# A change to a kernel

A Trainium2 kernel in Tile. Each change is traced through the code before it is run; then its result is given, and at the end why.

## The inputs

From the reference program:

~~~python
kernel_name = 'mk_gnn_preln_d2_gnn_r8_570a43'
~~~

The reference program's inputs, by name, type and shape:

~~~text
x: float32 [6250, 160]
src: int32 [100000]
dst: int32 [100000]
edge_attr_16: float32 [100000, 16]
edge_attr_4: float32 [100000, 4]
node_vec1: float32 [6250, 1]
L0_gnn_wm000: float32 [64, 1, 64]
L0_gnn_wm011: float32 [64, 1, 32]
L0_gnn_wm101: float32 [32, 1, 32]
L0_gnn_wm110: float32 [32, 1, 64]
L0_gnn_lm0: float32 [64, 64]
L0_gnn_lm1: float32 [32, 32]
L0_gnn_wu000: float32 [64, 64, 64]
L0_gnn_wu011: float32 [64, 32, 32]
L0_gnn_wu101: float32 [32, 64, 32]
L0_gnn_wu110: float32 [32, 32, 64]
L0_gnn_lu0: float32 [64, 64]
L0_gnn_lu1: float32 [32, 32]
L1_gnn_W_ss: float32 [64, 64]
L1_gnn_W_sv: float32 [64, 32]
L1_gnn_W_vs: float32 [32, 32]
L1_gnn_W_vv: float32 [32, 64]
L1_gnn_W_rad: float32 [160, 16]
L1_gnn_b_rad: float32 [160]
L1_gnn_L_s: float32 [64, 64]
L1_gnn_L_v: float32 [32, 32]
~~~

## The kernel

This version passes the check below. Parts that the changes do not touch are left out, as marked.

~~~python
import itertools
import math
from contextlib import ExitStack, nullcontext
import numpy as np
import concourse.bass as bass
import concourse.tile as tile
from concourse import mybir
from concourse.ap import dram_disjoint_views
from concourse.masks import make_identity
from concourse._compat import with_exitstack
F32 = mybir.dt.float32
I32 = mybir.dt.int32
# ... lines 13 to 15 left out
OP = mybir.AluOpType
PSUM = bass.MemoryType.PSUM
DRAM = bass.MemoryType.DRAM
P = 128
M0, M1 = 64, 32
V = 3 * M1
F = M0 + V
NT = 3
GB = 6
NTAB = 4
AHEAD = 3
WT = 12
BW = 25
WP = 2
NBIN = 256
CAP = 512
DW = 24
GN = 500
GP = 512
NV = 16
CW = 4
EPS = 1e-5
def pad_row(n):
    return n + P
@with_exitstack
def gnn_kernel(ctx: ExitStack, tc: tile.TileContext, a: dict, out: bass.AP):
    nc = tc.nc
    x = a["x"]
    N = x.shape[0]
    ET = a["src"].shape[1]
    E = ET * P
    T1W = F + M1 + 3 * M0
    oC1, oS1, oB1 = 0, M1, M1 + F
    ROWS = -(-(N + P + 1) // P) * P
    const = ctx.enter_context(tc.tile_pool(name="const", bufs=1))
    dram = ctx.enter_context(tc.tile_pool(name="dram", bufs=1, space=DRAM))
    T1 = dram.tile([ROWS, T1W], F32, name="T1")
    T0 = dram.tile([N + DW, 5 * F], F32, name="T0s")
# ... lines 54 to 59 stand in the diff
    agg = [dram.tile([ROWS, F], F32, name=f"wagg{j}") for j in range(2)]
    ident = const.tile([P, P], F32, name="ident")
    make_identity(nc, ident)
    zero = const.tile([P, 644], F32, name="zero")
    nc.gpsimd.memset(zero, 0.0)
    def weight(pool, name, scales=()):
        src = a[name]
        t = pool.tile(list(src.shape), F32, name="w_" + name)
        nc.scalar.dma_start(t, src)
        for lo, hi, s in scales:
            nc.vector.tensor_scalar_mul(t[:, lo:hi], t[:, lo:hi], s)
        return t
    i3, i2 = 1.0 / math.sqrt(3.0), 1.0 / math.sqrt(2.0)
    c96, c8, c32 = 1.0 / math.sqrt(96.0), 1.0 / 8.0, 1.0 / math.sqrt(32.0)
    def index(pool, n):
        t = pool.tile([P, ET], I32, name=n + "_i")
        nc.sync.dma_start(t, a[n])
        return t
# ... lines 78 to 81 left out
    def iota(name, pattern, base, step, dtype=F32, pool=const):
        t = pool.tile([P] + [c for _, c in pattern], dtype, name=name)
# ... lines 84 to 87 left out
    NB = N // BW
    assert NB * BW == N and NB <= NBIN and ET % WP == 0 and GN % (4 * BW) == 0
# ... lines 90 to 101 left out
    def check(cp, cpp):
# ... lines 103 to 113 left out
        nc.vector.tensor_single_scalar(r2, r, float(BW), op=OP.is_ge)
# ... lines 115 to 120 left out
        ones = []
# ... lines 122 to 180 left out
        nc.vector.scalar_tensor_tensor(bad, dst_f, float(N), bad, op0=OP.is_lt, op1=OP.mult)
# ... lines 182 to 189 left out
        one = cp.tile([P, 1], F32, name="one")
        nc.gpsimd.memset(one, 1.0)
        fp = cpp.tile([1, 3], F32, name="fp", tag="small")
        nc.tensor.matmul(fp, one, tot, start=True, stop=True)
# ... lines 194 to 198 left out
    def norm_relu(pool, xt, dst, bl):
        nb, most = len(bl), bl[0][1]
        mv = pool.tile([P, 4, 2], F32, name="mv")
        st = pool.tile([P, 4, 6], F32, name="st")
        if bl[-1][1] < most:
            nc.gpsimd.memset(mv[:, nb - 1], 0.0)
        for b, (_, rows) in enumerate(bl):
            nc.vector.bn_stats(st[:rows, b], xt[:rows, b])
            nc.vector.bn_aggr(mv[:rows, b], st[:rows, b])
        sd = pool.tile([P, 4], F32, name="sd")
        nc.vector.tensor_scalar_add(sd[:most, :nb], mv[:most, :nb, 1], EPS)
        nc.scalar.activation(sd[:most, :nb], sd[:most, :nb], AF.Sqrt)
        rs = pool.tile([P, 4], F32, name="rs")
        nc.vector.reciprocal(rs[:most, :nb], sd[:most, :nb])
        nm = pool.tile([P, 4], F32, name="nm")
        nc.vector.scalar_tensor_tensor(nm[:most, :nb], mv[:most, :nb, 0], -1.0, rs[:most, :nb],
                                       op0=OP.mult, op1=OP.mult)
        for b, (_, rows) in enumerate(bl):
            nc.scalar.activation(dst[:rows, b], xt[:rows, b], AF.Relu,
                                 bias=nm[:rows, b:b + 1], scale=rs[:rows, b:b + 1])
    def transposed(pool, psum, h, bl, lo, hi, name):
        p = psum.tile([P, 4 * P], F32, name="ptr")
        w = hi - lo
        for b, (c, rows) in enumerate(bl):
            nc.tensor.transpose(p[:w, c:c + rows], h[:rows, b, lo:hi], ident[:rows, :rows])
        t = pool.tile([w, 4 * P], F32, name=name)
        n = sum(bl[-1])
        nc.scalar.copy(t[:, :n], p[:w, :n])
        return t
# ... lines 228 to 233 left out
    def transfer(eng, tab, t, r0, n, store=False):
        f = n // P
        for lo, hi, rows in ((0, f, P), (f, f + 1, n - f * P)):
            if hi > lo and rows:
                d = rows_of(tab, r0 + lo * P, (hi - lo) * rows, rows)
                if store:
                    eng.dma_start(d, t[:rows, lo:hi])
                else:
                    eng.dma_start(t[:rows, lo:hi], d)
    def blocks_of(n):
        return [(c, min(P, n - c)) for c in range(0, n, P)]
    groups = [(r0, min(GN, N - r0)) for r0 in range(0, N, GN)]
    def tables(wp, pool, pt, pm):
        for lo in range(0, 5 * F, 400):
            nc.scalar.dma_start(T0[N:N + DW, lo:lo + 400], zero[:DW, :400])
        for lo in range(N, ROWS, P):
            hi = min(lo + P, ROWS)
# ... lines 251 to 260 left out
        starts = list(range(0, N, 4 * P))
        xts = {}
        def load(g):
            xts[g] = pool.tile([P, 4, F], F32, name="xt", bufs=6)
            transfer(nc.sync, x, xts[g], starts[g], min(4 * P, N - starts[g]))
        for g in range(min(5, len(starts))):
            load(g)
        for g, r0 in enumerate(starts):
# ... lines 269 to 271 left out
            bl = blocks_of(n)
            xt = xts.pop(g)
            h = pool.tile([P, 4, F], F32, name="h")
            norm_relu(pool, xt, h, bl)
            xo = pool.tile([P, 4, F], F32, name="xo")
            for b, (_, rows) in enumerate(bl):
                nc.gpsimd.tensor_tensor(xo[:rows, b], xt[:rows, b], h[:rows, b], op=OP.add)
            transfer(nc.gpsimd, xs, xo, r0, n, store=True)
            ps = pt.tile([P, 4 * P], F32, name="ptr")
            pv = pt.tile([P, 4 * P], F32, name="ptr")
            for b, (c, rows) in enumerate(bl):
                nc.tensor.transpose(ps[:M0, c:c + rows], h[:rows, b, 0:M0], ident[:rows, :rows])
                nc.tensor.transpose(pv[:V, c:c + rows], h[:rows, b, M0:F], ident[:rows, :rows])
            s = pool.tile([M0, 4 * P], F32, name="sT")
            v = pool.tile([V, 4 * P], F32, name="vT")
            nc.vector.tensor_copy(s[:, :n], ps[:M0, :n])
            nc.scalar.copy(v[:, :n], pv[:V, :n])
            parts = [pool.tile([M0, 4 * P], BF16, name=f"s{j}") for j in range(3)]
            rest = pool.tile([M0, 4 * P], F32, name="rest")
            nc.scalar.copy(parts[0][:, :n], ps[:M0, :n])
# ... lines 292 to 297 stand in the diff
                    q, c = divmod(r0 + lo, GN)
                    nc.scalar.dma_start(hT[q, 0:M0, c:c + hi - lo], s[:, lo:hi])
# ... lines 300 to 305 stand in the diff
            for b, (c, rows) in enumerate(bl):
                pp = pm.tile([P, 1024], F32, name="pp")
                nc.tensor.matmul(pp[:rows, 0:160], s[:, c:c + rows], s0, start=True, stop=True)
                nc.tensor.matmul(pp[:rows, 512:896], v[:, c:c + rows], v0, start=True, stop=True)
                nc.vector.tensor_copy(tb[:rows, b, 0:2, 0:M0], pp[:rows, 0:128].rearrange("p (j f) -> p j f", j=2))
                nc.scalar.copy(td[:rows, b, 0:3 * 192].rearrange("p (k c) -> p k c", k=3)[:, :, 0:M1],
                               pp[:rows, None, 128:160].to_broadcast([rows, 3, M1]))
                nc.vector.tensor_copy(tb[:rows, b, 2:5, 0:M0],
                                      pp[:rows, 704:896].rearrange("p (j f) -> p j f", j=3))
                nc.scalar.copy(tb[:rows, b, 0:2, M0:F], pp[:rows, 512:704].rearrange("p (j f) -> p j f", j=2))
            transfer(nc.sync, T0, tt[:, :20 * F].rearrange("p (b c) -> p b c", b=4), r0, n, store=True)
        for t in agg:
            clear(t)
    def scatter():
        with ExitStack() as s:
            wp = s.enter_context(tc.tile_pool(name="sw", bufs=1))
            big = s.enter_context(tc.tile_pool(name="sb", bufs=2))
            pool = s.enter_context(tc.tile_pool(name="se", bufs=3))
            deep = s.enter_context(tc.tile_pool(name="sd", bufs=8))
            pc = s.enter_context(tc.tile_pool(name="spc", bufs=4, space=PSUM))
            pm = s.enter_context(tc.tile_pool(name="spm", bufs=2, space=PSUM))
            bins = iota("bins", [[1, NBIN]], 0, 0, pool=wp)
            binb = wp.tile([P, NBIN], F16, name="binb")
            nc.vector.tensor_copy(binb, bins)
            row = iota("row", [[0, 1]], 0, 1, pool=wp)
            upto = wp.tile([P, P], F16, name="upto")
            every = wp.tile([P, P], F16, name="every")
            nc.vector.tensor_scalar(upto, lane, row, None, op0=OP.is_gt)
            nc.gpsimd.memset(every, 1.0)
            lo_i = wp.tile([P, NBIN], I32, name="lo_i")
            hi_i = wp.tile([P, NBIN], I32, name="hi_i")
# ... lines 337 to 346 left out
            G = 2 * WP
            CB = 4 * G
            blk = None
            for t0 in range(0, ET, G):
# ... lines 351 to 358 left out
                pr = pm.tile([P, G, 256], F32, name="pmsg")
                rec = pool.tile([P, G, F + 1], F32, name="rec")
                pos = pool.tile([P, G], F32, name="pos")
                for w in range(t0 // WP, (t0 + nt) // WP):
                    tw = pool.tile([5 * DW, F], F32, name="tw", bufs=6)
                    at = nc.sync.value_load(pair_i[0:1, w:w + 1], min_val=0, max_val=N - 1) \
                        if blk is None else None
                    if blk is not None:
                        with tc.issue_after(blk):
                            at = nc.sync.value_load(pair_i[0:1, w:w + 1], min_val=0, max_val=N - 1)
                    blk = nc.sync.dma_start(tw, T0[bass.ds(at, DW), :].rearrange("n (j f) -> (n j) f", j=5)).ins
                    o = (w * WP % CB) * P
                    d = pool.tile([5 * DW, WP, P], F32, name="d")
                    nc.vector.scalar_tensor_tensor(d.rearrange("p t e -> p (t e)"), dstb[:, o:o + WP * P],
                                                   pairl[:5 * DW, w:w + 1], attb[:, o:o + WP * P],
                                                   op0=OP.is_equal, op1=OP.mult)
                    for i in range(WP):
                        t = w * WP + i
                        j = t - t0
                        hot = deep.tile([P, NBIN], F16, name="hot")
                        nc.vector.tensor_scalar(hot, binb, qb[:, t:t + 1], None, op0=OP.is_equal)
                        rank = pc.tile([P, NBIN], F32, name="rank")
                        nc.tensor.matmul(rank, every, seen, start=True, stop=False)
                        nc.tensor.matmul(rank, upto, hot, start=False, stop=True)
                        before, seen = seen, deep.tile([P, NBIN], F16, name="seen")
                        nc.vector.tensor_tensor(seen, before, hot, op=OP.add)
                        junk = pool.tile([P, NBIN], F32, name="junk")
                        nc.vector.tensor_tensor_reduce(junk, rank, hot, 1.0, 0.0, OP.mult, OP.add,
                                                       accum_out=pos[:, j:j + 1])
                        nc.tensor.matmul(pr[:, j, :F], d[:, i], tw, start=True, stop=True)
                pos_i = pool.tile([P, G], I32, name="pos_i")
                nc.vector.tensor_copy(pos_i[:, :nt], pos[:, :nt])
                nc.vector.tensor_copy(rec[:, :nt, F], src_f[:, t0:t0 + nt])
                nc.scalar.copy(rec[:, :nt, 0:F], pr[:, :nt, 0:F])
                for j in range(nt):
                    nc.gpsimd.indirect_dma_start(
                        out=views[(t0 + j) % NV][:, :], out_offset=bass.IndirectOffsetOnAxis(ap=pos_i[:, j:j + 1], axis=0),
                        in_=rec[:, j], in_offset=None)
    def update():
        with ExitStack() as s:
            wp = s.enter_context(tc.tile_pool(name="uw", bufs=1))
# ... lines 400 to 408 stand in the diff
            def scaled(name, scale):
                t = weight(wp, name)
                nc.vector.tensor_scalar_mul(t, t, scale)
                return t
            w000 = scaled("f000", f0)
            w110 = scaled("f110", f0 * i3)
            w1 = scaled("f1", f1)
            lu0 = scaled("flu0", c8)
            lu1 = scaled("lu1", c32)
            n0 = weight(wp, "fn0", [(0, 32, i3 * c8 * i2), (32, 96, c8 * i2)])
            n1 = weight(wp, "n1", [(0, 288, i3 * c32 * i2)])
            s1 = wp.tile([P, 28 + M1], F32, name="s1")
            nc.gpsimd.memset(s1, 0.0)
# ... lines 422 to 430 stand in the diff
            nc.gpsimd.iota(node, pattern=[[BW, 4], [1, 32]], base=0, channel_multiplier=0,
                           allow_small_or_imprecise_dtypes=True)
# ... lines 433 to 611 stand in the diff
            gat = s.enter_context(tc.tile_pool(name="wgat", bufs=AHEAD + 2))
            pool = s.enter_context(tc.tile_pool(name="we", bufs=3))
            ep = s.enter_context(tc.tile_pool(name="wep", bufs=2))
            once = s.enter_context(tc.tile_pool(name="wonce", bufs=1))
            pg = s.enter_context(tc.tile_pool(name="wpg", bufs=2, space=PSUM))
            pa = s.enter_context(tc.tile_pool(name="wpa", bufs=2, space=PSUM))
            rad = weight(once, "rad")
            attr = edge_attr(once)
            src_i = index(once, "src")
            CH = 22
            got, blocks = {}, {}
            def gather(u):
                t0, nt = tiles[u]
                got[u] = gat.tile([P, NT, T1W], F32, name="wgot")
                for i in range(nt):
                    nc.gpsimd.indirect_dma_start(
                        out=got[u][:, i], out_offset=None, in_=T1[:, :],
                        in_offset=bass.IndirectOffsetOnAxis(ap=src_i[:, t0 + i:t0 + i + 1], axis=0))
# ... lines 630 to 632 left out
            for u, (t0, nt) in enumerate(tiles):
                if u + AHEAD < len(tiles):
                    gather(u + AHEAD)
                w, first = t0 // WT, t0 % WT
                if not first:
                    acc = pa.tile([P, F], F32, name="acc")
                last = min((w + 1) * WT, ET) - 1
                hot = pool.tile([P, NT, P], F32, name="hot")
                nc.vector.tensor_tensor(hot[:, :nt], lane[:, None, :].to_broadcast([P, nt, P]),
                                        rel[:, t0:t0 + nt, None].to_broadcast([P, nt, P]), op=OP.is_equal)
                q, half = t0 // GB, t0 % GB // NT
                k = q // CH
                if k not in blocks:
                    nq = min(CH, a["attr16"].shape[1] - k * CH)
                    blocks[k] = ep.tile([GB * 16 + 1, CH, P], F32, name="wblk")
# ... lines 648 to 679 left out
    def last():
        with tc.tile_pool(name="fw", bufs=1) as wp, tc.tile_pool(name="f", bufs=3) as pool, \
                tc.tile_pool(name="fp1", bufs=2, space=PSUM) as pt, tc.tile_pool(name="fp2", bufs=2, space=PSUM) as pm:
            ls = weight(wp, "ls", [(0, 64, c8)])
            lv = weight(wp, "lv", [(0, 96, c32)])
            for r0 in range(0, N, 4 * P):
                n = min(4 * P, N - r0)
                bl = blocks_of(n)
                ts = []
# ... lines 689 to 695 left out
                sT = transposed(pool, pt, ts[0], bl, 0, M0, "sT")
                vT = transposed(pool, pt, ts[0], bl, M0, F, "vT")
# ... lines 698 to 703 left out
    def general():
        with ExitStack() as gs:
            const = gs.enter_context(tc.tile_pool(name="gconst", bufs=1))
            keep = gs.enter_context(tc.tile_pool(name="gkeep", bufs=1))
            parts(const, keep)
    def parts(const, keep):
        T0W = 2 * F + M1 + 3 * M0
        T1W = F + M1 + 3 * M0
        oC0, oB0 = 2 * F, 2 * F + M1
        oC1, oB1 = F, F + M1
        NB = -(-N // P)
        NG = -(-NB // 4)
        T0 = dram.tile([ROWS, T0W], F32, name="gT0")
        T1 = dram.tile([ROWS, T1W], F32, name="gT1")
# ... lines 718 to 733 left out
        def norm_relu(pool, xt, dst, nb, rows):
            mv = pool.tile([P, 4, 2], F32, name="mv")
            st = pool.tile([P, 4, 6], F32, name="st")
            for b in range(nb):
                nc.vector.bn_stats(st[:rows, b], xt[:rows, b])
                nc.vector.bn_aggr(mv[:rows, b], st[:rows, b])
            sd = pool.tile([P, 4], F32, name="sd")
            nc.vector.tensor_scalar_add(sd[:rows, :nb], mv[:rows, :nb, 1], EPS)
            nc.scalar.activation(sd[:rows, :nb], sd[:rows, :nb], AF.Sqrt)
            rs = pool.tile([P, 4], F32, name="rs")
            nc.vector.reciprocal(rs[:rows, :nb], sd[:rows, :nb])
            nm = pool.tile([P, 4], F32, name="nm")
            nc.vector.scalar_tensor_tensor(nm[:rows, :nb], mv[:rows, :nb, 0], -1.0, rs[:rows, :nb],
                                           op0=OP.mult, op1=OP.mult)
            for b in range(nb):
                nc.scalar.activation(dst[:rows, b], xt[:rows, b], AF.Relu,
                                     bias=nm[:rows, b:b + 1], scale=rs[:rows, b:b + 1])
        def transposed(pool, psum, h, nb, rows, lo, hi, name, eng):
            p = psum.tile([P, 4 * P], F32, name="ptr")
            w = hi - lo
            for b in range(nb):
                nc.tensor.transpose(p[:w, b * rows:(b + 1) * rows], h[:rows, b, lo:hi],
                                    ident[:rows, :rows])
            t = pool.tile([w, 4 * P], F32, name=name)
            if eng == "v":
                nc.vector.tensor_copy(t[:, :nb * rows], p[:w, :nb * rows])
            else:
                nc.scalar.copy(t[:, :nb * rows], p[:w, :nb * rows])
            return t
        pw = const.tile([P, 1], F32, name="pw")
        pw25 = const.tile([P, 1], F32, name="pw25")
        with tc.tile_pool(name="pwp", bufs=1) as pwp:
# ... lines 766 to 772 left out
        groups = []
# ... lines 774 to 786 left out
        with tc.tile_pool(name="a", bufs=2) as pool, tc.tile_pool(name="ap1", bufs=2, space=PSUM) as pt, \
                tc.tile_pool(name="ap2", bufs=2, space=PSUM) as pm:
# ... lines 789 to 796 left out
                tt = pool.tile([P, 4, T0W], F32, name="tt")
# ... lines 798 to 838 left out
                    got[u] = gat.tile([P, NT, W], F32, name="got")
# ... lines 840 to 920 left out
            wp = s.enter_context(tc.tile_pool(name="wp", bufs=1))
            pool = s.enter_context(tc.tile_pool(name="c", bufs=1))
            two = s.enter_context(tc.tile_pool(name="c2", bufs=2))
            prod = s.enter_context(tc.tile_pool(name="prod", bufs=6))
            py = s.enter_context(tc.tile_pool(name="py", bufs=4, space=PSUM))
            pu = s.enter_context(tc.tile_pool(name="pu", bufs=1, space=PSUM))
            pt = s.enter_context(tc.tile_pool(name="pt", bufs=2, space=PSUM))
# ... lines 928 to 942 left out
            pick = wp.tile([V, V, M1], F32, name="pick")
# ... lines 944 to 953 left out
            s1 = wp.tile([P, 92 + V], F32, name="s1")
# ... lines 955 to 972 left out
                    p = pt.tile([P, 4 * P], F32, name="ptr")
# ... lines 974 to 996 left out
                out0 = pu.tile([P, 4 * P], F32, name="out0")
                out1 = pu.tile([V, 4 * P], F32, name="out1")
# ... lines 999 to 1003 left out
                def second():
                    for pr, o, w in queue.pop(0):
                        left[o] -= 1
                        nc.tensor.matmul(outs[o][:, :cols], w, pr[:, :cols], start=False, stop=left[o] == 0)
# ... lines 1008 to 1012 left out
                        pr = prod.tile([P, 4 * P], F32, name="pr")
# ... lines 1014 to 1022 left out
                u0 = pool.tile([M0, 4 * P], F32, name="u0")
                u1 = pool.tile([V, 4 * P], F32, name="u1")
# ... lines 1025 to 1027 left out
            def back(u0, u1, g, r0, n, nb, rows):
                h = hh[g]
                for b in range(nb):
                    c = slice(b * rows, (b + 1) * rows)
                    p = pt.tile([P, 4 * P], F32, name="ptr")
                    nc.tensor.transpose(p[:rows, 0:M0], u0[:, c], ident[:M0, :M0])
                    nc.tensor.transpose(p[:rows, M0:F], u1[:, c], ident[:V, :V])
                    nc.vector.tensor_add(xh[g][:rows, b], xh[g][:rows, b], p[:rows, 0:F])
                norm_relu(pool, xh[g], h, nb, rows)
                sT = transposed(pool, pt, h, nb, rows, 0, M0, "sT", "s")
                vT = transposed(pool, pt, h, nb, rows, M0, F, "vT", "s")
                tt = pool.tile([P, 4, T1W], F32, name="tt")
                for b in range(nb):
                    c = slice(b * rows, (b + 1) * rows)
                    p = pt.tile([P, 4 * P], F32, name="ptr")
                    for lo, lhs, w in ((0, sT, n0[:, 0:64]), (64, vT, n1[:, 0:96]),
                                       (160, sT, n0[:, 64:96]), (192, vT, n1[:, 96:288])):
                        nc.tensor.matmul(p[:rows, lo:lo + w.shape[1]], lhs[:, c], w, start=True, stop=True)
                    nc.scalar.copy(tt[:rows, b], p[:rows, :T1W])
                nc.sync.dma_start(rows_of(T1, r0, n, rows), tt[:rows, :nb])
# ... lines 1048 to 1058 left out
        with tc.tile_pool(name="f", bufs=3) as pool, tc.tile_pool(name="fp1", bufs=2, space=PSUM) as pt, \
# ... lines 1060 to 1074 left out
    with tc.tile_pool(name="aw", bufs=1) as wp, tc.tile_pool(name="a", bufs=2) as pool, \
            tc.tile_pool(name="ap1", bufs=2, space=PSUM) as pt, tc.tile_pool(name="ap2", bufs=2, space=PSUM) as pm:
        with tc.tile_pool(name="chk", bufs=1) as cp, tc.tile_pool(name="chkp", bufs=1, space=PSUM) as cpp:
# ... lines 1078 to 1115 left out
    nq = -(-nt // GB)
# ... lines 1117 to 1137 left out
    lu0 = np.zeros((M0, P), L0["lu0"].dtype)
# ... lines 1139 to 1163 left out
    back = np.empty_like(perm)
    back[perm] = np.arange(F)
    return np.ascontiguousarray(r.results[0]["out"][:, back])
~~~

## The check

Each version is built for the chip and then run in the instruction-level simulator with its race detector on. The run must end, and the outputs must be finite and agree with the reference within bounds. A version can fail by a data race, a semaphore race, a deadlock, NaN or inf, wrong values, a read of memory that it has not written, or a refusal by the build. The simulator fills memory that was never written with NaN and refuses most reads of bytes that still belong to an earlier tile. Tile gives a tile its slot at its first write; tiles of one tag take their slots in the order in which the code first writes them, while other ready work may be reordered; a deadlock over slots is found when the kernel is built.

## Change 1, to the kernel above

~~~diff
--- before.py
+++ after.py
@@ -54,6 +54,7 @@
     NG = -(-N // GN)
     hT = dram.tile([NG, F, GP], F32, name="hT")
     hX = dram.tile([NG, 3, M0, GP], BF16, name="hX")
+    hV = dram.tile([NG, 3, 2 * M1, GP], BF16, name="hV")
     xs = dram.tile([N, F], F32, name="xs")
     hs = dram.tile([N, F], F32, name="hs")
     msgs = dram.tile([E + CAP, F + 1], F32, name="msgs")
@@ -292,6 +293,12 @@
             nc.gpsimd.tensor_tensor(rest[:, :n], s[:, :n], parts[0][:, :n], op=OP.subtract)
             nc.gpsimd.tensor_copy(parts[1][:, :n], rest[:, :n])
             nc.gpsimd.tensor_tensor(parts[2][:, :n], rest[:, :n], parts[1][:, :n], op=OP.subtract)
+            vparts = [pool.tile([2 * M1, 4 * P], BF16, name=f"v{j}") for j in range(3)]
+            vrest = pool.tile([2 * M1, 4 * P], F32, name="vrest")
+            nc.scalar.copy(vparts[0][:, :n], pv[:2 * M1, :n])
+            nc.vector.tensor_tensor(vrest[:, :n], pv[:2 * M1, :n], vparts[0][:, :n], op=OP.subtract)
+            nc.scalar.copy(vparts[1][:, :n], vrest[:, :n])
+            nc.vector.tensor_tensor(vparts[2][:, :n], vrest[:, :n], vparts[1][:, :n], op=OP.subtract)
             cut = min(GN - r0 % GN, n)
             for lo, hi in ((0, cut), (cut, n)):
                 if hi > lo:
@@ -300,6 +307,7 @@
                     nc.scalar.dma_start(hT[q, M0:F, c:c + hi - lo], v[:, lo:hi])
                     for j in range(3):
                         nc.gpsimd.dma_start(hX[q, j, :, c:c + hi - lo], parts[j][:, lo:hi])
+                    nc.gpsimd.dma_start(hV[q, j, :, c:c + hi - lo], vparts[j][:, lo:hi])
             tt = stage[g % 3]
             tb = tt[:, :20 * F].rearrange("p (b j f) -> p b j f", b=4, j=5)
             td = tt[:, 2 * F + M0:2 * F + M0 + 20 * F].rearrange("p (b c) -> p b c", b=4)
@@ -400,9 +408,10 @@
             pool = s.enter_context(tc.tile_pool(name="u", bufs=1))
             two = s.enter_context(tc.tile_pool(name="u2", bufs=2))
             recs = s.enter_context(tc.tile_pool(name="ur", bufs=3))
-            wide = s.enter_context(tc.tile_pool(name="ux", bufs=5))
-            prod = s.enter_context(tc.tile_pool(name="prod", bufs=8))
-            py = s.enter_context(tc.tile_pool(name="py", bufs=4, space=PSUM))
+            wide = s.enter_context(tc.tile_pool(name="ux", bufs=4))
+            prod = s.enter_context(tc.tile_pool(name="prod", bufs=4))
+            pprod = s.enter_context(tc.tile_pool(name="pprod", bufs=3))
+            py = s.enter_context(tc.tile_pool(name="py", bufs=2, space=PSUM))
             pu = s.enter_context(tc.tile_pool(name="pu", bufs=1, space=PSUM))
             pt = s.enter_context(tc.tile_pool(name="pt", bufs=2, space=PSUM))
             f0, f1 = 1.0 / math.sqrt(5120.0), 1.0 / 64.0
@@ -422,9 +431,11 @@
             for i in range(4):
                 nc.gpsimd.memset(s1[32 * i:32 * i + 32, 28 + i:29 + i], 1.0)
             pick = wp.tile([V, M1, M0], BF16, name="pick")
+            pickv = wp.tile([V, M1, M1], BF16, name="pickv")
             for i in range(3):
                 c = slice(M1 * i, M1 * i + M1)
                 nc.vector.tensor_copy(pick[c], ident[c, c, None].to_broadcast([M1, M1, M0]))
+                nc.vector.tensor_copy(pickv[c], ident[c, c, None].to_broadcast([M1, M1, M1]))
             both = wp.tile([P, M0], F32, name="both")
             nc.vector.tensor_add(both, ident[:, 0:M0], ident[:, M0:P])
             node = wp.tile([P, 4, 32], F32, name="node")
@@ -433,179 +444,277 @@
             nc.gpsimd.memset(node[:, :, BW:], -1.0)
             quad = wp.tile([P, 4, BW], F32, name="quad")
             nc.vector.tensor_copy(quad, ident.rearrange("p (b n) -> p b n", b=4)[:, :, 0:BW])
-            def sums(r0, n, into):
-                blocks = []
-                for q in range(0, n // BW, 4):
-                    b0 = r0 // BW + q
-                    nq = min(4, n // BW - q)
-                    rec = recs.tile([P, 4, 4, F + 1], F32, name="urec")
-                    for b in range(nq):
-                        with tc.issue_after(last[-1]) if last else nullcontext():
-                            at = nc.sync.value_load(start_i[0:1, b0 + b:b0 + b + 1], min_val=0, max_val=E)
-                        last.append(nc.sync.dma_start(rec[:, b], msgs[bass.ds(at, CAP), :]
-                                                      .rearrange("(p i) f -> p i f", i=4)).ins)
+            last = []
+            quads = [(g, q) for g, (_, n) in enumerate(groups) for q in range(0, n // BW, 4)]
+            got = {}
+            def fetch(k):
+                if k >= len(quads):
+                    return
+                g, q = quads[k]
+                b0, nq = groups[g][0] // BW + q, min(4, groups[g][1] // BW - q)
+                got[g, q] = recs.tile([P, 4, 4, F + 1], F32, name="urec")
+                for b in range(nq):
+                    with tc.issue_after(last[-1]) if last else nullcontext():
+                        at = nc.sync.value_load(start_i[0:1, b0 + b:b0 + b + 1], min_val=0, max_val=E)
+                    last.append(nc.sync.dma_start(got[g, q][:, b], msgs[bass.ds(at, CAP), :]
+                                                  .rearrange("(p i) f -> p i f", i=4)).ins)
+            def sums(g, a):
+                r0, n = groups[g]
+                qs = [(q, min(4, n // BW - q)) for q in range(0, n // BW, 4)]
+                hots, ags = [], []
+                def ones(q, nq):
                     rl = two.tile([P, 4, 4], F32, name="rl")
-                    nc.vector.tensor_scalar_add(rl[:, :nq], rec[:, :nq, :, F], -float(b0 * BW))
+                    nc.scalar.activation(rl[:, :nq], got[g, q][:, :nq, :, F], AF.Copy, bias=-float(r0 + q * BW))
                     hot = two.tile([P, 4, 4, 32], F32, name="uhot")
                     nc.vector.tensor_tensor(hot[:, :nq], node[:, :nq, None, :].to_broadcast([P, nq, 4, 32]),
                                             rl[:, :nq, :, None].to_broadcast([P, nq, 4, 32]), op=OP.is_equal)
+                    hots.append(hot)
+                ones(*qs[0])
+                yield
+                for j, (q, nq) in enumerate(qs):
                     p = pt.tile([P, 4 * P], F32, name="ptr")
+                    rec, hot = got.pop((g, q)), hots.pop(0)
                     for i in range(4):
                         for b in range(nq):
                             nc.tensor.matmul(p[32 * b:32 * b + 32, :F], hot[:, b, i], rec[:, b, i, 0:F],
                                              start=i == 0, stop=i == 3, tile_position=(0, 32 * b))
-                    ag = pool.tile([P, 4, P], F32, name="ag", bufs=6)
+                    fetch(quads.index((g, q)) + 3)
+                    yield
                     w = 32 * nq
+                    ag = pool.tile([P, 4, P], F32, name="ag", bufs=5)
                     nc.scalar.copy(ag[:w, 0].rearrange("p (i f) -> p i f", i=2),
                                    p[:w, None, 0:M0].to_broadcast([w, 2, M0]))
                     nc.scalar.copy(ag[:w, 1:].rearrange("p k (i f) -> p k i f", i=4),
                                    p[:w, M0:F].rearrange("p (k f) -> p k f", k=3)[:, :, None]
                                    .to_broadcast([w, 3, 4, M1]))
-                    blocks.append((ag, q * BW, nq))
+                    ags.append(ag)
+                    if j + 1 < len(qs):
+                        ones(*qs[j + 1])
                     yield
-                outs = []
-                for j in range(4):
-                    p = pt.tile([P, 4 * P], F32, name="ptr")
-                    for ag, c, nq in blocks:
-                        nc.tensor.matmul(p[:, c:c + nq * BW], ag[:32 * nq, j],
-                                         quad[:32 * nq, :nq].rearrange("p b n -> p (b n)"), start=True, stop=True)
-                    t = two.tile([P, 4 * P], F32, name=f"a{j}")
-                    nc.scalar.copy(t[:, :n], p[:, :n])
-                    outs.append(t)
-                    yield
-                into.append(outs)
+                for j in range(5):
+                    if j:
+                        nc.scalar.copy(a[:, j - 1, :n], p[:, :n])
+                    if j < 4:
+                        p = pt.tile([P, 4 * P], F32, name="ptr")
+                        for ag, (q, nq) in zip(ags, qs):
+                            nc.tensor.matmul(p[:, q * BW:(q + nq) * BW], ag[:32 * nq, j],
+                                             quad[:32 * nq, :nq].rearrange("p b n -> p (b n)"), start=True, stop=True)
+                        yield
             def loads(g, n):
                 x0 = two.tile([M0, 4 * P], F32, name="x0")
                 nc.sync.dma_start(x0[:, :n], hT[g, 0:M0, :n])
-                x1 = two.tile([V, 4 * P], F32, name="x1")
+                x1 = pool.tile([V, 4 * P], F32, name="x1")
                 nc.sync.dma_start(x1[:, :n], hT[g, M0:F, :n])
                 x1k = two.tile([P, 3, 4 * P], F32, name="x1k")
                 for i in range(4):
                     nc.sync.dma_start(x1k[M1 * i:M1 * i + M1, :, :n],
                                       hT[g, M0:F, :n].rearrange("(k v) n -> v k n", k=3))
                 x3 = two.tile([V, 2, 4 * P], BF16, name="x3")
+                v3 = two.tile([V, 2, 4 * P], BF16, name="v3")
                 for i in range(3):
-                    nc.sync.dma_start(x3[M1 * i:M1 * i + M1, :, :n],
-                                      hX[g, i, :, :n].rearrange("(s u) n -> u s n", s=2))
-                return x0, x1, x1k, x3
-            def rows(g, n, lo):
-                t = wide.tile([P, CW, 4 * P], F32, name="xb")
-                for i in range(4):
-                    src = hT[g, lo:lo + CW * 4, :n].rearrange("(c i) n -> i c n", i=4)
-                    (nc.sync if i % 2 else nc.scalar).dma_start(
-                        t[M1 * i:M1 * i + M1, :, :n], src[i:i + 1].to_broadcast([M1, CW, n]))
-                return t
-            def products(g, n, sides, ag, side):
-                x0, x1, x1k, x3 = sides
-                a0, a1k = ag[0], ag[1:]
-                halves = (slice(0, M0), slice(M0, P))
-                out0 = pu.tile([P, 4 * P], F32, name="out0")
-                out1 = pu.tile([V, 4 * P], F32, name="out1")
-                outs = (out0, out1)
-                nc.tensor.matmul(out0[:M0, :n], lu0, x0[:, :n], start=True, stop=False)
-                nc.tensor.matmul(out1[:, :n], lu1, x1[:, :n], start=True, stop=False)
-                rounds = []
-                for c in range(0, 32, 2):
-                    rounds.append([("x", c + i, a0, 0, halves[i], w000[:, c + i]) for i in range(2)])
-                for c in range(0, 24, 2):
-                    rounds.append([("v", c + i, a1k[(c + i) // 8], 0, halves[i], w110[:, (c + i) % 8])
-                                   for i in range(2)])
-                for c in range(8):
-                    rounds.append([("y", c, k, 1, slice(M1 * k, M1 * k + M1), s1[:, 28 - 4 * c:][:, :M1])
-                                   for k in range(3)])
-                left = {}
-                for r in rounds:
-                    for e in r:
-                        left[e[3], e[4].start] = left.get((e[3], e[4].start), 0) + (2 if e[0] == "y" else 1)
-                fresh = {(0, M0)}
-                queue, xb = [], {}
-                def second():
-                    for pr, o, part, w in queue.pop(0):
+                    c = slice(M1 * i, M1 * i + M1)
+                    nc.sync.dma_start(x3[c, :, :n], hX[g, i, :, :n].rearrange("(s u) n -> u s n", s=2))
+                    nc.sync.dma_start(v3[c, :, :n], hV[g, i, :, :n].rearrange("(s u) n -> u s n", s=2))
+                return x0, x1, x1k, x3, v3
+            halves = (slice(0, M0), slice(M0, P))
+            plan = [((t + 0.5) / 16, "x", 2 * t) for t in range(16)] + \
+                   [((t + 0.5) / 6, "v", 2 * t) for t in range(6)] + \
+                   [((t + 0.6) / 6, "g", 12 + 2 * t) for t in range(6)] + \
+                   [((t + 0.4) / 8, "y", t) for t in range(8)]
+            plan = [(kind, c) for _, kind, c in sorted(plan)]
+            class Group:
+                def __init__(self, g):
+                    self.g = g
+                    self.r0, self.n = groups[g]
+                    self.a = two.tile([P, 4, 4 * P], F32, name="a")
+                    self.side = loads(g, self.n)
+                    self.sums = sums(g, self.a)
+                    self.early = {}
+                    self.begun = False
+                def begin(self):
+                    x0, x1 = self.side[:2]
+                    n = self.n
+                    self.begun = True
+                    self.out0 = pu.tile([P, 4 * P], F32, name="out0")
+                    self.out1 = pu.tile([V, 4 * P], F32, name="out1")
+                    nc.tensor.matmul(self.out0[:M0, :n], lu0, x0[:, :n], start=True, stop=False)
+                    nc.tensor.matmul(self.out1[:, :n], lu1, x1[:, :n], start=True, stop=False)
+                    self.left = {(0, 0): 28, (0, M0): 28, (1, 0): 16, (1, M1): 16, (1, 2 * M1): 16}
+                    self.fresh = {(0, M0)}
+                def repeat(self, c):
+                    lo = M0 + 4 * c
+                    xb = self.early[c] = wide.tile([P, 2, 4 * P], F32, name="xb")
+                    for i in range(4):
+                        src = hT[self.g, lo:lo + 8, :self.n].rearrange("(c i) n -> i c n", i=4)
+                        nc.sync.dma_start(xb[M1 * i:M1 * i + M1, :, :self.n],
+                                          src[i:i + 1].to_broadcast([M1, 2, self.n]))
+                def ahead(self, c):
+                    n = self.n
+                    pr = pprod.tile([P, 2, 4 * P], F32, name="ppr")
+                    nc.gpsimd.tensor_tensor(pr[:, :, :n], self.early[c][:, :, :n],
+                                            self.a[:, 1 + c // 8, None, :n].to_broadcast([P, 2, n]), op=OP.mult)
+                    self.early[c] = pr
+                def first(self, kind, c):
+                    n, a = self.n, self.a
+                    x0, x1, x1k, x3, v3 = self.side
+                    if kind == "g":
+                        return [(self.early.pop(c), 0, [(halves[i], w110[:, (c + i) % 8]) for i in range(2)])]
+                    y = py.tile([P, 2, 4 * P], F32, name="y")
+                    if kind == "y":
+                        for i, (half, rhs) in enumerate(zip(halves, (x0[:, :n], a[halves[1], 0, :n]))):
+                            nc.tensor.matmul(y[:, i, :n], w1[half, c], rhs, start=True, stop=True)
+                        res = []
+                        for i, other in enumerate((a[:, 1:, :n], x1k[:, :, :n])):
+                            pr = prod.tile([P, 3, 4 * P], F32, name="pr")
+                            nc.vector.tensor_tensor(pr[:, :, :n], y[:, i, None, :n].to_broadcast([P, 3, n]), other,
+                                                    op=OP.mult)
+                            res.append((pr, 1, [(slice(M1 * k, M1 * k + M1), s1[:, 28 - 4 * c:][:, :M1])
+                                                for k in range(3)]))
+                        return res
+                    for i in range(2):
+                        if kind == "x":
+                            u = 2 * (c + i)
+                            w, rhs = pick[:, u % M1:u % M1 + 2], x3[:, u // M1, :n]
+                        else:
+                            u = 4 * (c + i)
+                            w, rhs = pickv[:, u % M1:u % M1 + 4], v3[:, u // M1, :n]
+                        nc.tensor.matmul(y[:, i, :n], w.rearrange("p i v -> p (i v)"), rhs, start=True, stop=True)
+                    pr = prod.tile([P, 3, 4 * P], F32, name="pr")
+                    j = 0 if kind == "x" else 1 + c // 8
+                    nc.vector.tensor_tensor(pr[:, :2, :n], y[:, :, :n], a[:, j, None, :n].to_broadcast([P, 2, n]),
+                                            op=OP.mult)
+                    ws = (w000[:, c], w000[:, c + 1]) if kind == "x" else (w110[:, c % 8], w110[:, (c + 1) % 8])
+                    return [(pr, 0, list(zip(halves, ws)))]
+                def second(self, pr, o, parts):
+                    out = (self.out0, self.out1)[o]
+                    for i, (part, w) in enumerate(parts):
                         k = o, part.start
-                        left[k] -= 1
-                        nc.tensor.matmul(outs[o][part, :n], w, pr[:, :n], start=k in fresh, stop=left[k] == 0)
-                        fresh.discard(k)
-                def times(one, other):
-                    pr = prod.tile([P, 4 * P], F32, name="pr")
-                    nc.vector.tensor_tensor(pr[:, :n], one, other, op=OP.mult)
-                    return pr
-                def first(w, rhs):
-                    y = py.tile([P, 4 * P], F32, name="y")
-                    nc.tensor.matmul(y[:, :n], w, rhs, start=True, stop=True)
-                    return y[:, :n]
-                for j, r in enumerate(rounds):
-                    made = []
-                    c = r[0][1]
-                    if r[0][0] == "y":
-                        ys = [first(w1[half, c], rhs[half, :n]) for half, rhs in zip(halves, (x0, a0))]
-                        for y, others in zip(ys, (a1k, [x1k[:, k] for k in range(3)])):
-                            made += [(times(y, others[k][:, :n]), o, part, w) for _, _, k, o, part, w in r]
-                    elif r[0][0] == "x":
-                        ys = [first(pick[:, (2 * e[1]) % M1:][:, :2].rearrange("p i v -> p (i v)"),
-                                    x3[:, 2 * e[1] // M1, :n]) for e in r]
-                        made = [(times(y, e[2][:, :n]),) + e[3:] for y, e in zip(ys, r)]
-                    else:
-                        if c % CW == 0:
-                            xb = rows(g, n, M0 + 4 * c)
-                        made = [(times(xb[:, e[1] % CW, :n], e[2][:, :n]),) + e[3:] for e in r]
-                    queue.append(made)
-                    if len(queue) > 3 or r[0][0] == "y" and len(queue) > 1:
-                        second()
-                        if len(queue) > 1 and r[0][0] != "y":
-                            second()
-                    next(side, None)
+                        self.left[k] -= 1
+                        nc.tensor.matmul(out[part, :self.n], w, pr[:, i, :self.n], start=k in self.fresh,
+                                         stop=self.left[k] == 0)
+                        self.fresh.discard(k)
+                def done(self):
+                    return not any(self.left.values())
+                def back(self):
+                    r0, n = self.r0, self.n
+                    bl = blocks_of(n)
+                    nb, most = len(bl), bl[0][1]
+                    u0 = pool.tile([P, 4 * P], F32, name="u0")
+                    u1 = pool.tile([V, 4 * P], F32, name="u1")
+                    nc.scalar.copy(u0[:, :n], self.out0[:, :n])
+                    nc.scalar.copy(u1[:, :n], self.out1[:, :n])
+                    yield
+                    xo = pool.tile([P, 4, F], F32, name="uxo")
+                    transfer(nc.sync, xs, xo, r0, n)
+                    yield
+                    yield
+                    ps = {}
+                    for b in range(nb + 1):
+                        if b < nb:
+                            c, rows = bl[b]
+                            p = ps[b] = pt.tile([P, 4 * P], F32, name="ptr")
+                            nc.tensor.matmul(p[:rows, 0:M0], u0[:, c:c + rows], both, start=True, stop=True)
+                            nc.tensor.transpose(p[:rows, M0:F], u1[:, c:c + rows], ident[:V, :V])
+                        if b:
+                            rows = bl[b - 1][1]
+                            nc.vector.tensor_add(xo[:rows, b - 1], xo[:rows, b - 1], ps.pop(b - 1)[:rows, 0:F])
+                        yield
+                    transfer(nc.sync, xs, xo, r0, n, store=True)
+                    mv = pool.tile([P, 4, 2], F32, name="mv")
+                    st = pool.tile([P, 4, 6], F32, name="st")
+                    if bl[-1][1] < most:
+                        nc.gpsimd.memset(mv[:, nb - 1], 0.0)
+                    for b, (_, rows) in enumerate(bl):
+                        nc.vector.bn_stats(st[:rows, b], xo[:rows, b])
+                    yield
+                    for b, (_, rows) in enumerate(bl):
+                        nc.vector.bn_aggr(mv[:rows, b], st[:rows, b])
+                    sd = pool.tile([P, 4], F32, name="sd")
+                    nc.vector.tensor_scalar_add(sd[:most, :nb], mv[:most, :nb, 1], EPS)
+                    nc.scalar.activation(sd[:most, :nb], sd[:most, :nb], AF.Sqrt)
+                    yield
+                    yield
+                    rs = pool.tile([P, 4], F32, name="rs")
+                    nc.vector.reciprocal(rs[:most, :nb], sd[:most, :nb])
+                    nm = pool.tile([P, 4], F32, name="nm")
+                    nc.vector.scalar_tensor_tensor(nm[:most, :nb], mv[:most, :nb, 0], -1.0, rs[:most, :nb],
+                                                   op0=OP.mult, op1=OP.mult)
+                    h = pool.tile([P, 4, F], F32, name="uh")
+                    for b, (_, rows) in enumerate(bl):
+                        nc.scalar.activation(h[:rows, b], xo[:rows, b], AF.Relu,
+                                             bias=nm[:rows, b:b + 1], scale=rs[:rows, b:b + 1])
+                    transfer(nc.sync, hs, h, r0, n, store=True)
+                    yield
+                    yield
+                    ts = []
+                    for lo, hi in ((0, M0), (M0, F)):
+                        p = pt.tile([P, 4 * P], F32, name="ptr")
+                        for b, (c, rows) in enumerate(bl):
+                            nc.tensor.transpose(p[:hi - lo, c:c + rows], h[:rows, b, lo:hi], ident[:rows, :rows])
+                        yield
+                        t = pool.tile([hi - lo, 4 * P], F32, name=f"uT{lo}")
+                        nc.scalar.copy(t[:, :n], p[:hi - lo, :n])
+                        ts.append(t)
+                    yield
+                    tt = pool.tile([P, 4, T1W], F32, name="utt")
+                    for b in range(nb + 1):
+                        if b < nb:
+                            c, rows = bl[b]
+                            p = ps[b] = pt.tile([P, 4 * P], F32, name="ptr")
+                            nc.tensor.matmul(p[:rows, 0:96], ts[0][:, c:c + rows], n0, start=True, stop=True)
+                            nc.tensor.matmul(p[:rows, 96:384], ts[1][:, c:c + rows], n1, start=True, stop=True)
+                        if b:
+                            rows = bl[b - 1][1]
+                            nc.scalar.copy(tt[:rows, b - 1], ps.pop(b - 1)[:rows, :T1W])
+                        yield
+                    transfer(nc.sync, T1, tt, r0, n, store=True)
+            eng = mybir.EngineType
+            with tc.manual_schedule(engines={eng.PE, eng.DVE, eng.Activation, eng.Pool}):
+                R = len(plan)
+                due = {4} | {r + i for r in range(5, 30, 5) for i in range(2)} | set(range(30, R))
+                stream = [(g, kind, c) for g in range(len(groups)) for kind, c in plan]
+                rows = [(i, g, c) for i, (g, kind, c) in enumerate(stream) if kind == "g"]
+                early = list(rows)
+                queue, backs, end = [], [], object()
+                def pop():
+                    grp, item = queue.pop(0)
+                    grp.second(*item)
+                    if not any(grp.left.values()):
+                        backs.append(grp.back())
+                        next(backs[-1])
+                for k in range(3):
+                    fetch(k)
+                gs = {0: Group(0)}
+                for _ in gs[0].sums:
+                    pass
+                for i, (g, kind, c) in enumerate(stream):
+                    r = i % R
+                    if r == 4 and g + 1 < len(groups):
+                        gs[g + 1] = Group(g + 1)
+                    while rows and rows[0][0] <= i + 9 and rows[0][1] in gs:
+                        gs[rows[0][1]].repeat(rows.pop(0)[2])
+                    while early and early[0][0] <= i + 4 and early[0][1] == g:
+                        gs[g].ahead(early.pop(0)[2])
+                    if r == 2:
+                        while queue and queue[0][0] is not gs[g]:
+                            pop()
+                        gs[g].begin()
+                    queue += [(gs[g], item) for item in gs[g].first(kind, c)]
+                    while len(queue) > 2 and queue[0][0].begun:
+                        pop()
+                    if r in due and g + 1 < len(groups):
+                        next(gs[g + 1].sums, end)
+                    for _ in range((r not in due) + (kind == "y")):
+                        while backs and next(backs[0], end) is end:
+                            backs.pop(0)
+                    if r == R - 1 and g + 1 < len(groups):
+                        for _ in gs[g + 1].sums:
+                            pass
                 while queue:
-                    second()
-                for _ in side:
-                    pass
-                u0 = pool.tile([P, 4 * P], F32, name="u0")
-                u1 = pool.tile([V, 4 * P], F32, name="u1")
-                nc.scalar.copy(u0[:, :n], out0[:, :n])
-                nc.scalar.copy(u1[:, :n], out1[:, :n])
-                return u0, u1
-            def back(u0, u1, r0, n):
-                bl = blocks_of(n)
-                xo = pool.tile([P, 4, F], F32, name="uxo")
-                transfer(nc.sync, xs, xo, r0, n)
-                for b, (c, rows) in enumerate(bl):
-                    p = pt.tile([P, 4 * P], F32, name="ptr")
-                    nc.tensor.matmul(p[:rows, 0:M0], u0[:, c:c + rows], both, start=True, stop=True)
-                    nc.tensor.transpose(p[:rows, M0:F], u1[:, c:c + rows], ident[:V, :V])
-                    nc.vector.tensor_add(xo[:rows, b], xo[:rows, b], p[:rows, 0:F])
-                    yield
-                transfer(nc.sync, xs, xo, r0, n, store=True)
-                h = pool.tile([P, 4, F], F32, name="uh")
-                norm_relu(pool, xo, h, bl)
-                transfer(nc.sync, hs, h, r0, n, store=True)
-                yield
-                sT = transposed(pool, pt, h, bl, 0, M0, "sT")
-                yield
-                vT = transposed(pool, pt, h, bl, M0, F, "vT")
-                yield
-                tt = pool.tile([P, 4, T1W], F32, name="utt")
-                for b, (c, rows) in enumerate(bl):
-                    p = pt.tile([P, 4 * P], F32, name="ptr")
-                    nc.tensor.matmul(p[:rows, 0:96], sT[:, c:c + rows], n0, start=True, stop=True)
-                    nc.tensor.matmul(p[:rows, 96:384], vT[:, c:c + rows], n1, start=True, stop=True)
-                    nc.scalar.copy(tt[:rows, b], p[:rows, :T1W])
-                    yield
-                transfer(nc.sync, T1, tt, r0, n, store=True)
-            last = []
-            into = []
-            for _ in sums(*groups[0], into):
-                pass
-            sides = loads(0, groups[0][1])
-            rest = iter(())
-            for g, (r0, n) in enumerate(groups):
-                more = []
-                if g + 1 < len(groups):
-                    nxt = loads(g + 1, groups[g + 1][1])
-                    more.append(sums(*groups[g + 1], into))
-                u = products(g, n, sides, into[g], itertools.chain(rest, *more))
-                sides = nxt
-                rest = back(*u, r0, n)
-            for _ in rest:
-                pass
+                    pop()
+                for t in backs:
+                    for _ in t:
+                        pass
     tiles = [(t, min(NT, ET - t)) for t in range(0, ET, NT)]
     def windows():
         with ExitStack() as s:
~~~

### Trace

1. The hunks in order.
- Hunk 1: new DRAM tile `hV` [NG, 3, 64, 512] BF16.
- Hunk 2: in `tables`, new tags `v0`, `v1`, `v2` (64 x 512 BF16) and `vrest` (F32), made from PSUM `pv[:64]`.
- Hunk 3: one DMA per cut from `vparts[j]` into `hV[q, j]`.
- Hunk 4: pools in `update`: `ux` 5 to 4, `prod` 8 to 4, new `pprod` 3, `py` 4 to 2.
- Hunk 5: new `pickv` [96, 32, 32] BF16.
- Hunk 6: `fetch`, rewritten `sums`, `loads` with `v3`, class `Group`, `back` split by yields, and a loop under `tc.manual_schedule`.

2. Hunk 2 operands. `nc.tensor.transpose(pv[:V, ...])` writes rows 0 to 95, so `pv[:64]` is written over columns 0 to n. `vrest = pv - vparts[0]` has one PSUM input and one SBUF input, within VectorE's limit of one PSUM tensor input. The last subtraction reads two SBUF tiles that both start at partition 0, so the quadrants agree. The three BF16 terms split the F32 value. The arithmetic is legal.

3. Hunk 3, who fills `hV`? The lines are:
`for j in range(3):`
`    nc.gpsimd.dma_start(hX[q, j, ...], parts[j]...)`
`nc.gpsimd.dma_start(hV[q, j, ...], vparts[j]...)`
The `hV` line stands at the column of `for j`, four columns left of the `hX` line, so it belongs to the `if hi > lo:` body. By hand for g=0, r0=0, n=512: cut=500. For (0, 500), q=0, c=0: `hX[0,0]`, `hX[0,1]` and `hX[0,2]` are written, then j stays 2 and only `hV[0,2,:,0:500]` is written. For (500, 512), q=1, c=0: only `hV[1,2,:,0:12]`. A middle trip, r0=1024, gives q=2, c=24 and again j=2. The final trip has the same shape. Planes `hV[q,0]` and `hV[q,1]` have no writer in any printed line. A loop just above always binds j, so there is no name error.

4. Could an omitted line write those planes? `hV` is a name introduced by this diff, and its only uses are the declaration, this store and the load in `loads`. The omitted lines are unchanged code and cannot name it. The question stays open only for how it is read.

5. The reader. In `loads`, `for i in range(3)` does `nc.sync.dma_start(v3[c, :, :n], hV[g, i, :, :n]...)`. For i=0 partitions 0 to 31 of `v3` take `hV[0,0]`, for i=1 partitions 32 to 63 take `hV[0,1]`, and for i=2 partitions 64 to 95 take written data. Thus 64 of 96 partitions receive never-written DRAM, which the simulator has filled with NaN.

6. Does it reach arithmetic? In `first`, kind "v" with c=0, i=0: u=0, `w = pickv[:, 0:4]` becomes [96, 128], and `rhs = v3[:, 0, :n]` is [96, 500]. The contraction runs over all 96 partitions. `pickv` contains zeros and ones, but zero times NaN is NaN, so every column of y is NaN. The product with `a[:, 1]` goes into `pr`, and `second` accumulates it into `out0`, then `u0`, `xo`, `hs` and T1. No mask removes it.

7. Does an earlier failure exist, at build? PSUM in `update`: `py` 2 slots of [2, 512] F32 is 4 banks, `pu` out0 and out1 2 banks, `pt` 2 banks, 8 in all, exactly full. SBUF per partition: `ux` goes from 5 x 8 KiB to 4 x 4 KiB (-24), `prod` from 8 x 2 to 4 x 6 (+8), `pprod` +12, `v3` +4, `pickv` +2, `x1` -2, `ag` -2, while `a` keeps 16. The net of the main tiles is about -2 KiB. The `tables` total cannot be formed from the printed lines; growth there is 5 KiB times that pool's buffer count.

8. Slots and deadlock. The sorted plan starts x0, y0, v0, x2, g12. At a group change the queue holds at most x and two y products when `begin` comes at r=2; the v product is the fourth `prod` tile, and the pops follow. Four slots suffice. At r=2 the old group's items are popped first, so `back`'s first step reads `out0` and `out1` before `begin` rewrites them. For `pt`, the sequence ps[b], a `sums` tile, ps[b+1] makes TensorE wait until ps[b] or the `sums` tile has been read; the VectorE work up to the add of ps[b] needs only work written before ps[b+1]. No cycle appears.

9. Accumulation counts. `(0,0)` and `(0,64)`: 16 x, 6 v and 6 g rounds are 28 each. Each `out1` quadrant: 8 y rounds with two products are 16. Both match `left`. Upper `out0` rows start through `fresh` in other quadrants than `lu0`'s, and zero regions are per bank and quadrant, as the Trainium skill's PSUM page says. Indices: v reaches u = 4*11 = 44 to 47, inside 64 rows, and `g` covers c=12 to 23.

10. Early tiles. `repeat` runs up to nine rounds before use and `ahead` up to four. The first g row of a group is at r=4, so `ahead` runs at r=0, after `gs[g].sums` was drained at R-1 of the preceding group. `fetch` runs three quads ahead on three `urec` slots, each time after the matmuls that read the popped one. These close.

11. Weighing. The certain fault on every schedule is step 3: two of the three `hV` planes are never stored and are then loaded and multiplied. The stated simulator behaviour for unwritten memory is a NaN fill, and the DRAM tile belongs to no earlier tile; so the expected first symptom is NaN on the way through `v3` and `y`. A report worded as an uninitialised read is the nearest alternative. A build refusal from `tables` space or the manual schedule is less likely.

Verdict before the run: it produces NaN or inf (chance of passing: 3 in 100).

### Result

The version produced NaN or inf.

~~~text
NonfiniteError: hV_64 has 32000 nan elements, 100%
~~~

## Trying a fix

Step 3 of the trace found this fault. The message's `hV_64` is the DRAM tile `hV`, and 32000 = 64 x 500 is one plane's 64 rows over the first group's 500 columns, all NaN: a plane that the dedented store never writes. The store belongs inside `for j`.

~~~diff
--- before.py
+++ after.py
@@ -308,5 +308,5 @@
                     for j in range(3):
                         nc.gpsimd.dma_start(hX[q, j, :, c:c + hi - lo], parts[j][:, lo:hi])
-                    nc.gpsimd.dma_start(hV[q, j, :, c:c + hi - lo], vparts[j][:, lo:hi])
+                        nc.gpsimd.dma_start(hV[q, j, :, c:c + hi - lo], vparts[j][:, lo:hi])
             tt = stage[g % 3]
             tb = tt[:, :20 * F].rearrange("p (b j f) -> p b j f", b=4, j=5)
~~~

With the store in the loop, all three planes are written over the same columns that `loads` reads, so 96 partitions of `v3` hold data. The patch adds only DMAs, no tile. The build already accepted the space and the slots of this version. What remains is a fault in the new `update` loop that NaN hid, such as wrong sums or a race; by steps 8 to 10 this looks unlikely. Chance of passing: 88 in 100.

The patched version passed the check.

The run confirms that storing all three `hV` planes removes the NaN, and that nothing hidden behind it fails the check; the patched version was not run on a chip. The patch cures the fault: the data that `v3` needs is now written. It gives up no part of the change. The code shows no second place to mend.

## Why change 1 failed

The deciding rule comes from the stated check: memory that was never written is filled with NaN, so a plane without a store cannot be loaded as data. Before the change no `hV` existed, and the `hX` store stood inside `for j in range(3):`.

A chip would be harmed too, not run: DRAM would supply whatever it held in place of `vparts[0]` and `vparts[1]`, the leading terms of the split, and the "v" products would be wrong.

The trace in hindsight. Step 3 decided it by running the loop by hand, and step 5 carried it to the load. Step 8 is false where it says "At r=2 the old group's items are popped first": two old items remain after the last round, one is popped at r=0 and the other at r=1, so none is left at r=2. Its conclusion holds, since `back` still starts before `begin`. Step 11 places the first symptom "on the way through `v3` and `y`"; the message names `hV` itself. The first result settles the doubt between a NaN report and an uninitialised-read report, and shows that the build went through, although step 7 left the space total of `tables` unformed. The patched version passed, so no second fault showed in the rewritten `update`.

To carry over. When a change adds a buffer that is stored in parts, run the storing loop by hand, indentation included, and list the parts that it writes against the parts that the reader loads.
